# A change to a kernel

A Trainium2 kernel in Tile for eight cores. Each change is traced through the code before it is run; then its result is given, and at the end why.

## The inputs

From the reference program:

~~~python
kernel_name = 'mk_seq_preln_d1_jaxref_r4_e4cb5b'
~~~

The reference program's inputs, by name, type and shape, before any split over the cores:

~~~text
L0_attn_x: bfloat16 [8, 1024, 256]
L0_attn_ln1_g: bfloat16 [256]
L0_attn_ln1_b: bfloat16 [256]
L0_attn_ln2_g: bfloat16 [256]
L0_attn_ln2_b: bfloat16 [256]
L0_attn_Wr: bfloat16 [256, 256]
L0_attn_Ww: bfloat16 [256, 256]
L0_attn_Wk: bfloat16 [256, 256]
L0_attn_Wv: bfloat16 [256, 256]
L0_attn_Wo: bfloat16 [256, 256]
L0_attn_time_decay: bfloat16 [256]
L0_attn_time_first: bfloat16 [256]
L0_attn_Wkey: bfloat16 [1024, 256]
L0_attn_Wval: bfloat16 [256, 1024]
L0_attn_Wrec: bfloat16 [256, 256]
L0_ffn_expert_sel: bfloat16 [32, 256]
L0_ffn_keys: bfloat16 [32, 256, 128]
L0_ffn_values: bfloat16 [32, 128, 256]
~~~

## The kernel

This version passes the check below.

~~~python
import math
from contextlib import ExitStack
import concourse.bass as bass
import concourse.tile as tile
from concourse import mybir
from concourse.masks import make_identity
AF = mybir.ActivationFunctionType
ALU = mybir.AluOpType
BF = mybir.dt.bfloat16
F32 = mybir.dt.float32
S, D, F, NE, P = 1024, 256, 1024, 32, 128
EPS = 1e-5
LN_SCALE = 2.0 ** -37
WKV_EPS = 1e-8
TMAX = 256
TILES = [1, 2, 2, 2, 1]
STARTS = [0, 1, 3, 5, 7]
NCH = len(TILES)
LEAD = 2
MOE = "abcdefgh"[:NCH]
NWARM = 160
ORDER = (
    "0000000000XX0010000000XX01111WW1110WWW0000WWWWWWWWWW01111010000100100000011WW11W00022210022111W11000"
    "0002112002W22W002000W00W11W1111000WWWWW2211111113022WWWWW2000W00021111W12220001021121112200000003111"
    "1000003130114112210011001100002211211122200131111000000a111112a33a2311233a22aaa221111a333a33a2a1112a"
    "222222a11311113333a111aa222231a11333333a2aa22224aaa23aa33aa333122bbb4b2222b33333bb44b222bbbb22223223"
    "33332222233344bbb3333bbb222222bb34bbbb222bbbb222bba44222244bb22bbbb244222444bbb332bbb22bbbbb44444444"
    "bbbbbbbbbbbb4444bbc33c33344bc4c44333ccc4434444333ccc3333444433cccccc333cc333333334cccccc4c4333ccc333"
    "3ccc3333cb3ccc334443344cccccc444c34344444444cccc3444ccccccccccc444ccc4dd444dc4444dd444dddddc44dddddd"
    "ddddddddd444ddddddddddddddddddddddddddddd44cddddddeedeeeedeeeeeeeeeeeeeeeeeeeedeeeeeee"
)
CHOICE = (
    "xWr=A xWv=A n100=V tx00=V tx01=V db0=P db1=V mn0=V rw0=V n200=P oo0=P ty00=A "
    "ty01=A kx00=A kk00=P kx02=A kk02=P kx04=A kk04=P kx06=A kk06=V mr0=P oa0=V yc0=A "
    "gc0=V gc4=A gc8=A gc12=A gc16=V gc20=A gc24=A gc28=A n110=A n111=P tx10=V tx11=V "
    "mn1=V rw1=V n210=A n211=P oo1=P ty10=A ty11=A kx10=A kk10=P kx12=A kk12=V kx14=A "
    "kk14=P kx16=A kk16=P mr1=V oa1=V n310=A n311=P yc1=A sg1=P sm1_2=P sm1_4=V sm1_8=P "
    "sm1_10=P sm1_14=V sm1_16=V sm1_20=P sm1_22=V sm1_26=V sm1_28=V n120=P n121=P tx20=A tx21=A mn2=V "
    "rw2=P n220=P n221=P oo2=P ty20=A ty21=A kx20=A kk20=A kx22=A kk22=P kx24=A kk24=P "
    "kx26=A kk26=A mr2=V oa2=V n320=V n321=A yc2=V sg2=V sm2_2=P sm2_4=V sm2_8=P sm2_10=V "
    "sm2_14=V sm2_16=V sm2_20=V sm2_22=P sm2_26=V sm2_28=V n130=A n131=P tx30=A tx31=A mn3=V rw3=V "
    "n230=V n231=A oo3=P ty30=A ty31=A kx30=A kk30=P kx32=A kk32=V kx34=A kk34=P kx36=A "
    "kk36=A mr3=V oa3=V n330=P n331=V yc3=V sg3=P sm3_2=V sm3_4=V sm3_8=V sm3_10=V sm3_14=V "
    "sm3_16=V sm3_20=V sm3_22=V sm3_26=V sm3_28=V n140=A tx40=A tx41=A mn4=V rw4=P n240=V oo4=V "
    "ty40=A ty41=A kx40=A kk40=A kx42=A kk42=V kx44=A kk44=A kx46=V kk46=V mr4=V oa4=P "
    "n340=A yc4=A sg4=V sm4_4=V sm4_8=V sm4_16=V sm4_20=V sm4_28=V "
)
def input_shard_spec():
    return {"L0_attn_x": (("core_a", "core_b", "hbm"), None, None)}
def kernel(tc, ins, outs):
    nc = tc.nc
    out = outs[0]
    x = ins["L0_attn_x"]
    PSUM = bass.MemoryType.PSUM
    with ExitStack() as es:
        def pool(name, bufs, **kw):
            return es.enter_context(tc.tile_pool(name=name, bufs=bufs, **kw))
        const = pool("const", 1)
        work = pool("work", 1)
        small = pool("small", 6)
        scp = pool("scp", 4)
        krp = pool("krp", 4)
        gbp = pool("gbp", 8)
        dram = pool("dram", 1, space=bass.MemoryType.DRAM)
        psAs = [pool(f"psA{i}", n, space=PSUM) for i, n in enumerate((2, 2, 1))]
        psS = pool("psS", 2, space=PSUM)
        psO = pool("psO", 1, space=PSUM)
        nc.scalar.preload_act_table_set("natural_log_exp_and_others")
        ident = const.tile([P, P], BF, name="ident")
        make_identity(nc, ident[:])
        xt = [const.tile([P, TILES[c], D], BF, name=f"x{c}") for c in range(NCH)]
        def loadx(eng, c):
            eng.dma_start(out=xt[c][:], in_=x[0, STARTS[c] * P:(STARTS[c] + TILES[c]) * P, :].rearrange("(n p) d -> p n d", p=P))
        NV = 5
        colb = const.tile([P, NV, 2], BF, name="colb")
        colf = const.tile([P, NV, 2], F32, name="colf")
        def loadcol(eng, i, key):
            eng.dma_start(out=colb[:, i, :], in_=ins[key][:].rearrange("(h p) -> p h", p=P))
        def cvt(i, n):
            return nc.gpsimd.tensor_copy(colf[:, i:i + n, :], colb[:, i:i + n, :])
        g1, b1, tdec, g2, b2 = (colf[:, i, :] for i in range(NV))
        def loadT(name, key, rows, cols):
            t = const.tile([P, cols // P, rows], BF, name=name)
            nc.sync.dma_start_transpose(out=t[:], in_=ins[key][:, :])
            return t
        loadx(nc.sync, 0)
        loadcol(nc.scalar, 0, "L0_attn_ln1_g")
        loadcol(nc.scalar, 1, "L0_attn_ln1_b")
        WwT = loadT("WwT", "L0_attn_Ww", D, D)
        WkT = loadT("WkT", "L0_attn_Wk", D, D)
        plain = {}
        for w in ("Wr", "Wv"):
            plain[w] = work.tile([P, 2, D], BF, name={"Wr": "ew2", "Wv": "den2"}[w])
            (nc.scalar if w == "Wr" else nc.sync).dma_start(out=plain[w][:], in_=ins[f"L0_attn_{w}"][:, :].rearrange("(a p) d -> p a d", p=P))
        loadx(nc.sync, 1)
        loadcol(nc.sync, 2, "L0_attn_time_decay")
        loadcol(nc.sync, 3, "L0_attn_ln2_g")
        loadcol(nc.sync, 4, "L0_attn_ln2_b")
        WrT = const.tile([P, 2, D], BF, name="WrT")
        WvT = const.tile([P, 2, D], BF, name="WvT")
        WoT = loadT("WoT", "L0_attn_Wo", D, D)
        WkeyT = loadT("WkeyT", "L0_attn_Wkey", F, D)
        WrecT = loadT("WrecT", "L0_attn_Wrec", D, D)
        loadx(nc.sync, 2)
        WvalT = loadT("WvalT", "L0_attn_Wval", D, F)
        selT = loadT("selT", "L0_ffn_expert_sel", NE, D)
        for c in range(3, NCH):
            loadx(nc.sync, c)
        keys = const.tile([P, 2, NE, P], BF, name="keys")
        vals = const.tile([P, NE, D], BF, name="vals")
        for q in range(4):
            e0 = q * 8
            for h in range(2):
                nc.sync.dma_start(out=keys[:, h, e0:e0 + 8, :],
                                  in_=ins["L0_ffn_keys"][e0:e0 + 8, h * P:(h + 1) * P, :].rearrange("e p f -> p e f"))
            nc.sync.dma_start(out=vals[:, e0:e0 + 8, :],
                              in_=ins["L0_ffn_values"][e0:e0 + 8].rearrange("e f v -> f e v"))
        def cst(name, v):
            t = const.tile([P, 1], F32, name=name)
            nc.vector.memset(t[:], v)
            return t
        c_eps = cst("c_eps", EPS)
        c_eps2 = cst("c_eps2", EPS * EPS)
        dbc = const.tile([P, 2, TMAX], F32, name="dbc")
        decay = const.tile([P, 2], F32, name="decay")
        nc.gpsimd.memset(dbc[:], 1.0)
        def stats(src, tag, out):
            n = src.shape[1]
            mv = small.tile([P, n, 2], F32, name=f"mv{tag}")
            out.append(mv)
            sts = [small.tile([P, 6], F32, name=f"st{tag}{i}") for i in range(n)]
            for i in range(n):
                yield nc.vector.bn_stats(sts[i][:], src[:, i, :])
            for i in range(n):
                yield nc.vector.bn_aggr(mv[:, i, :], sts[i][:])
        def rstd(mv, bias, scale, tag, out):
            r = small.tile([P, mv.shape[1]], F32, name=f"r{tag}")
            out.append(r)
            yield nc.scalar.activation(r[:], mv[:, :, 1], AF.Ln, bias=bias[:], scale=scale)
            yield nc.scalar.activation(r[:], r[:], AF.Exp, scale=-0.5)
        last = {}
        engines = {"V": nc.vector, "P": nc.gpsimd, "A": nc.scalar}
        choice = dict(w.split("=") for w in CHOICE.split())
        def pick(key, default):
            return engines[choice.get(key, default)]
        def affine(eng, dst, src, scale, bias):
            if eng is nc.scalar:
                return eng.activation(dst, src, AF.Identity, bias=bias, scale=scale)
            return eng.tensor_scalar(dst, src, scale, bias, op0=ALU.mult, op1=ALU.add)
        def square(key, dst, src):
            eng = pick(key, "V")
            if eng is nc.scalar:
                return eng.activation(dst, src, AF.Square)
            return eng.tensor_tensor(dst, src, src, op=ALU.mult)
        def relu(key, dst, src):
            eng = pick(key, "A")
            if eng is nc.scalar:
                return eng.activation(dst, src, AF.Relu)
            return eng.tensor_scalar(dst, src, 0.0, None, op0=ALU.max)
        def copy(eng, dst, src):
            return eng.copy(dst, src) if eng is nc.scalar else eng.tensor_copy(dst, src)
        out1s, gbs, yTs, nms = {}, {}, {}, {}
        def normalize(key, dst, src, mv, r):
            n = src.shape[1]
            ks = [f"{key}{i}" for i in range(n)]
            nm = small.tile([P, n], F32, name="nm" + key[:2])
            if all(choice.get(k, "V") == "V" for k in ks):
                yield "C"
            else:
                yield negmr(nm, mv, r)
            for i, k in enumerate(ks):
                eng = pick(k, "V")
                if eng is nc.vector:
                    yield eng.tensor_scalar(dst[:, i, :], src[:, i, :], mv[:, i, 0:1], r[:, i:i + 1],
                                            op0=ALU.subtract, op1=ALU.mult), k
                else:
                    yield affine(eng, dst[:, i, :], src[:, i, :], r[:, i:i + 1], nm[:, i:i + 1]), k
        def negmr(nm, mv, r):
            return nc.vector.scalar_tensor_tensor(nm[:], mv[:, :, 0], -1.0, r, op0=ALU.mult, op1=ALU.mult)
        def one_plus_exp_neg(key, dst, ps, top):
            yield nc.scalar.activation(dst[:], ps[:], AF.Exp, scale=-1.0)
            yield pick(key, "V").tensor_scalar(dst[:], dst[:], top, 1.0, op0=ALU.min, op1=ALU.add), key
        def transpose_to(psA, key, dst, src, g=None, b=None):
            n = src.shape[1]
            ps = psA.tile([P, 2, n * P], BF, name="pa")
            for h in range(2):
                for i in range(n):
                    t = nc.tensor.transpose(ps[:, h, i * P:(i + 1) * P], src[:, i, h * P:(h + 1) * P], ident[:])
                yield t
            if g is None:
                yield copy(pick(key, "A"), dst[:], ps[:]), key
            else:
                for h in range(2):
                    k = f"{key}{h}"
                    yield affine(pick(k, "A"), dst[:, h, :], ps[:, h, :], g[:, h:h + 1], b[:, h:h + 1]), k
        def attn(c):
            NT = TILES[c]
            T = NT * P
            psA = psAs[c % 3]
            z = str(c % 3)
            xc = xt[c]
            res = []
            def wt(name, dt, shape=(P, 2, T)):
                return work.tile(list(shape), dt, name=name + z)
            yield from stats(xc, "1", res)
            mv = res[-1]
            if c == 0:
                yield from rstd(mv, c_eps2, 1.0 + EPS, "r1", res)
                r1 = res[-1]
            else:
                rj = small.tile([P, 2, NT], F32, name="rj")
                yield nc.gpsimd.tensor_scalar(rj[:, 0, :], mv[:, :, 1], 1.0 + EPS, EPS * EPS, op0=ALU.mult, op1=ALU.add)
                yield nc.gpsimd.tensor_scalar(rj[:, 1, :], mv[:, :, 1], EPS, None, op0=ALU.add)
                yield nc.scalar.activation(rj[:], rj[:], AF.Ln)
                yield nc.scalar.activation(rj[:], rj[:], AF.Exp, scale=-0.5)
                r1 = rj[:, 0, :]
                r0 = rj[:, 1, :]
            xn = wt("xn", BF, (P, NT, D))
            yield from normalize(f"n1{c}", xn, xc, mv, r1)
            xnT = wt("xnT", BF)
            if c == 0:
                yield cvt(0, 2)
            yield from transpose_to(psA, f"tx{c}", xnT, xn, g1, b1)
            if c == 0:
                yield nc.scalar.activation(decay[:], colb[:, 2, :], AF.Exp)
                for h in range(2):
                    yield pick(f"db{h}", "P").tensor_scalar(dbc[:, h, :], dbc[:, h, :], decay[:, h:h + 1], None, op0=ALU.mult), f"db{h}"
                yield cvt(3, 2)
            def proj(W):
                ps = psA.tile([P, 2, T], F32, name="pa")
                for h in range(2):
                    for k in range(2):
                        t = nc.tensor.matmul(ps[:, h, :], lhsT=W[:, k, h * P:(h + 1) * P], rhs=xnT[:, k, :],
                                             start=(k == 0), stop=(k == 1))
                return ps, t
            ew = wt("ew", F32)
            psw, t = proj(WwT)
            yield t
            yield nc.scalar.activation(ew[:], psw[:], AF.Exp)
            psk, t = proj(WkT)
            yield t
            yield nc.vector.tensor_tensor(ew[:], psk[:], ew[:], op=ALU.subtract)
            yield nc.scalar.activation(ew[:], ew[:], AF.Exp)
            ek = ew
            den = wt("den", F32)
            num = wt("num", BF)
            last[c] = [(den[:, h, T - 1:T], num[:, h, T - 1:T]) for h in range(2)]
            for h in range(2):
                yield nc.vector.tensor_tensor_scan(den[:, h, :], dbc[:, h, :T], ek[:, h, :], last[c - 1][h][0] if c else 0.0,
                                                   op0=ALU.mult, op1=ALU.add)
            psv, t = proj(WvT)
            yield t
            ev = wt("ev", F32)
            yield nc.vector.scalar_tensor_tensor(ev[:], psv[:], LN_SCALE, ek[:], op0=ALU.mult, op1=ALU.mult)
            psr, t = proj(WrT)
            yield t
            er = wt("er", F32)
            yield from one_plus_exp_neg(f"mn{c}", er, psr, 2.0 ** 40)
            yield nc.vector.scalar_tensor_tensor(er[:], den[:], WKV_EPS, er[:], op0=ALU.add, op1=ALU.mult)
            yield nc.scalar.activation(er[:], er[:], AF.Ln, scale=LN_SCALE)
            for h in range(2):
                yield nc.vector.tensor_tensor_scan(num[:, h, :], dbc[:, h, :T], ev[:, h, :], last[c - 1][h][1] if c else 0.0,
                                                   op0=ALU.mult, op1=ALU.add)
            lb = wt("lb", BF)
            yield nc.scalar.activation(lb[:], er[:], AF.Exp, scale=-1.0)
            rw = wt("rw", BF)
            yield pick(f"rw{c}", "V").tensor_tensor(rw[:], lb[:], num[:], op=ALU.mult), f"rw{c}"
            if c == 0:
                yield from rstd(mv, c_eps, 1.0, "r0", res)
                r0 = res[-1]
            nms[c] = const.tile([P, NT], F32, name=f"nm0_{c}")
            hh = wt("hh", F32, (P, NT, D))
            ps = psA.tile([P, NT, D], F32, name="pa")
            for i in range(NT):
                for k in range(2):
                    t = nc.tensor.matmul(ps[:, i, :], lhsT=rw[:, k, i * P:(i + 1) * P], rhs=WoT[:, k, :],
                                         start=(k == 0), stop=(k == 1))
            yield t
            for i in range(NT):
                yield nc.vector.scalar_tensor_tensor(hh[:, i, :], xc[:, i, :], r0[:, i:i + 1], ps[:, i, :],
                                                     op0=ALU.mult, op1=ALU.add)
            x2 = hh
            yield from stats(x2, "2", res)
            mv2 = res[-1]
            yield from rstd(mv2, c_eps, 1.0, "r2", res)
            r2 = res[-1]
            xn2 = wt("xn", BF, (P, NT, D))
            yield from normalize(f"n2{c}", xn2, x2, mv2, r2)
            yield negmr(nms[c], mv, r0)
            out1 = const.tile([P, NT, D], F32, name=f"out1_{c}")
            yield pick(f"oo{c}", "P").tensor_tensor(out1[:], x2[:], xc[:], op=ALU.add), f"oo{c}"
            x2T = wt("xnT", BF)
            yield from transpose_to(psA, f"ty{c}", x2T, xn2, g2, b2)
            kk = work.tile([P, 8, T], BF, name="kk" + z)
            FG = 2
            for f in range(0, 8, FG):
                ps = psA.tile([P, FG, T], F32, name="pa")
                for j in range(FG):
                    for k in range(2):
                        t = nc.tensor.matmul(ps[:, j, :], lhsT=WkeyT[:, k, (f + j) * P:(f + j + 1) * P], rhs=x2T[:, k, :],
                                             start=(k == 0), stop=(k == 1))
                yield t
                kr = krp.tile([P, FG, T], BF, name="kr" + z)
                yield relu(f"kx{c}{f}", kr[:], ps[:]), f"kx{c}{f}"
                yield square(f"kk{c}{f}", kk[:, f:f + FG, :], kr[:]), f"kk{c}{f}"
            ps = psA.tile([P, NT, D], F32, name="pa")
            for i in range(NT):
                for k in range(2):
                    t = nc.tensor.matmul(ps[:, i, :], lhsT=x2T[:, k, i * P:(i + 1) * P], rhs=WrecT[:, k, :],
                                         start=(k == 0), stop=(k == 1))
            yield t
            rr = wt("ev", F32, (P, NT, D))
            yield from one_plus_exp_neg(f"mr{c}", rr, ps, 2.0 ** 60)
            yield nc.scalar.activation(rr[:], rr[:], AF.Ln)
            yield nc.scalar.activation(rr[:], rr[:], AF.Exp, scale=-1.0)
            pv = psA.tile([P, NT, D], F32, name="pa")
            for i in range(NT):
                for k in range(8):
                    t = nc.tensor.matmul(pv[:, i, :], lhsT=kk[:, k, i * P:(i + 1) * P], rhs=WvalT[:, k, :],
                                         start=(k == 0), stop=(k == 7))
                    if k == 3:
                        yield t
                yield t
            yield nc.vector.tensor_tensor(rr[:], pv[:], rr[:], op=ALU.mult)
            yield pick(f"oa{c}", "V").tensor_tensor(out1[:], rr[:], out1[:], op=ALU.add), f"oa{c}"
            yield from stats(out1, "3", res)
            mv3 = res[-1]
            y = wt("xn", BF, (P, NT, D))
            if c == 0:
                yield nc.vector.tensor_scalar(y[:, 0, :], out1[:, 0, :], mv3[:, 0, 0:1], None, op0=ALU.subtract)
                lv = small.tile([P, 1], F32, name="lv")
                yield nc.scalar.activation(lv[:], mv3[:, :, 1], AF.Ln, bias=c_eps[:])
                nr = small.tile([P, 1], F32, name="nr")
                yield nc.scalar.activation(nr[:], lv[:], AF.Exp, scale=-0.5)
                sd = small.tile([P, 1], F32, name="sd")
                yield nc.scalar.activation(sd[:], lv[:], AF.Exp, scale=0.5)
                yield nc.gpsimd.tensor_scalar(nr[:], nr[:], -1.0, None, op0=ALU.mult)
            else:
                yield from rstd(mv3, c_eps, 1.0, "r3", res)
                r3 = res[-1]
                yield from normalize(f"n3{c}", y, out1, mv3, r3)
            yT = const.tile([P, 2, T], BF, name=f"yT{c}")
            yield from transpose_to(psA, f"yc{c}", yT, y)
            pl = psA.tile([P, NT, NE], F32, name="pa")
            for i in range(NT):
                for k in range(2):
                    t = nc.tensor.matmul(pl[:, i, :], lhsT=yT[:, k, i * P:(i + 1) * P], rhs=selT[:, k, :],
                                         start=(k == 0), stop=(k == 1))
            yield t
            sg = small.tile([P, NT, NE], F32, name="sg")
            yield nc.scalar.activation(sg[:], pl[:], AF.Exp, scale=-1.0 if c else nr[:])
            m8 = small.tile([P, NT, 8], F32, name="m8")
            gt = small.tile([P, NT, NE], BF, name="gt")
            gb = []
            if c == 0:
                yield nc.vector.tensor_scalar(sg[:], sg[:], 1.0, sd[:], op0=ALU.add, op1=ALU.mult)
                yield nc.vector.max(m8[:, 0, :], pl[:, 0, :])
                yield nc.vector.reciprocal(sg[:], sg[:])
            else:
                yield pick(f"sg{c}", "V").tensor_scalar(sg[:], sg[:], 2.0 ** 60, 1.0, op0=ALU.min, op1=ALU.add), f"sg{c}"
                for i in range(NT):
                    yield nc.vector.max(m8[:, i, :], pl[:, i, :])
                yield nc.scalar.activation(sg[:], sg[:], AF.Ln)
                yield nc.scalar.activation(sg[:], sg[:], AF.Exp, scale=-1.0)
            for i in range(NT):
                yield nc.vector.scalar_tensor_tensor(gt[:, i, :], pl[:, i, :], m8[:, i, 3:4], sg[:, i, :],
                                                     op0=ALU.is_ge, op1=ALU.mult)
            out1s[c], gbs[c], yTs[c] = out1, gb, yT
            if c == 0:
                g = const.tile([P, NE, T], BF, name="gb0")
                for q in range(0, NE, 4):
                    pg = psA.tile([P, 4, T], F32, name="pa")
                    for j in range(4):
                        t = nc.tensor.matmul(pg[:, j, :], lhsT=gt[:, 0, q + j:q + j + 1].to_broadcast([P, P]),
                                             rhs=ident[:], start=True, stop=True)
                    yield t
                    gb.append(g[:, q:q + 4, :])
                    yield copy(pick(f"gc{q}", "A"), g[:, q:q + 4, :], pg[:]), f"gc{q}"
            else:
                pg = psA.tile([NE, T], BF, name="pa")
                for i in range(NT):
                    t = nc.tensor.transpose(pg[:, i * P:(i + 1) * P], gt[:, i, :], ident[:])
                yield t
                gT = small.tile([NE, T], BF, name="gT")
                yield nc.vector.tensor_copy(gT[:], pg[:])
                gd = dram.tile([NE, T], BF, name=f"gd{c}")
                yield nc.sync.dma_start(out=gd[:], in_=gT[:])
                for q in range(4):
                    g = gbp.tile([P, 8, T], BF, name="gb")
                    for j in range(0, 8, 512 // T):
                        gb.append(g[:, j:j + 512 // T, :])
                    yield nc.sync.dma_start(out=g[:], in_=gd[q * 8:(q + 1) * 8, :].partition_broadcast(P))
        def moe(c):
            n = TILES[c]
            W = n * P
            G = 512 // W
            yT, gb, out1, nm = yTs[c], gbs[c], out1s[c], nms[c]
            acc = psO.tile([P, n, D], F32, name="acc")
            pend = []
            def keymm(e0):
                ps = psS.tile([P, G, W], F32, name="ps")
                for j in range(G):
                    for k in range(2):
                        t = nc.tensor.matmul(ps[:, j, :], lhsT=keys[:, k, e0 + j, :], rhs=yT[:, k, :],
                                             start=(k == 0), stop=(k == 1))
                yield t
                gsl = gb[e0 // G]
                sc = scp.tile([P, G, W], BF, name="sc")
                if c > 0 and (e0 // G) % 3 != 0:
                    sr = scp.tile([P, G, W], BF, name="sr")
                    yield nc.scalar.activation(sr[:], ps[:], AF.Relu)
                    yield pick(f"sm{c}_{e0}", "V").tensor_tensor(sc[:], sr[:], gsl, op=ALU.mult), f"sm{c}_{e0}"
                else:
                    yield nc.vector.scalar_tensor_tensor(sc[:], ps[:], 0.0, gsl, op0=ALU.max, op1=ALU.mult)
                pend.append((e0, sc))
            def accmm(e0, sc):
                for j in range(G):
                    e = e0 + j
                    for i in range(n):
                        t = nc.tensor.matmul(acc[:, i, :], lhsT=sc[:, j, i * P:(i + 1) * P], rhs=vals[:, e, :],
                                             start=(e == 0 and i == 0), stop=(e == NE - 1), skip_group_check=True)
                return t
            for e0 in range(0, NE, G):
                yield from keymm(e0)
                if len(pend) > LEAD:
                    yield accmm(*pend.pop(0))
            o = const.tile([P, n, D], BF, name=f"o{c}")
            every = const.tile([P, 8, n, D], BF, name=f"every{n}")
            with tc.collective(replica_groups=[list(range(8))], shared_outs=[every[:]], sems=1) as cc:
                (recv,) = cc.sems
                yield "C"
                while pend:
                    yield accmm(*pend.pop(0))
                for i in range(n):
                    yield nc.vector.scalar_tensor_tensor(o[:, i, :], acc[:, i, :], nm[:, i:i + 1], out1[:, i, :],
                                                         op0=ALU.add, op1=ALU.add)
                inc = cc.remote_dma_broadcast_einops(every[:], o[:], remote_sem=recv, repeat="R p n d -> S p R n d")
                cc.wait_inc(recv, inc, acquire=[every[:]])
            yield "C"
            r0 = STARTS[c] * P
            for i in range(n):
                for r in range(0, 8, 4):
                    eng = nc.scalar if c == NCH - 1 and r else nc.sync
                    t = eng.dma_start(out=out[r:r + 4, r0 + i * P:r0 + (i + 1) * P, :].rearrange("r p d -> p r d"),
                                      in_=every[:, r:r + 4, i, :])
            yield t
        def weights():
            for w, dst in (("Wr", WrT), ("Wv", WvT)):
                ps = psS.tile([P, 2, D], BF, name="ps")
                for k in range(2):
                    for a in range(2):
                        t = nc.tensor.transpose(ps[:, k, a * P:(a + 1) * P], plain[w][:, a, k * P:(k + 1) * P], ident[:])
                yield t
                yield copy(pick("x" + w, "V"), dst[:], ps[:]), "x" + w
        def warm():
            wps = psO.tile([P, P], F32, name="acc")
            for _ in range(NWARM):
                yield nc.tensor.matmul(wps[:], lhsT=ident[:], rhs=ident[:], start=True, stop=True)
        streams = {}
        def step(z):
            if z not in streams:
                streams[z] = warm() if z == "W" else weights() if z == "X" else moe(MOE.index(z)) if z in MOE else attn(int(z))
            return next(streams[z], None)
        E = mybir.EngineType
        cnt = {}
        with tc.manual_schedule(engines={E.PE, E.Activation, E.DVE, E.Pool, E.SP}):
            for z in ORDER:
                t = step(z)
                cnt[z] = cnt.get(z, -1) + 1
                tag = t[1] if isinstance(t, tuple) else "-"; t = t[0] if isinstance(t, tuple) else t; lastn = lastn if t is not None and type(t) is str else t.ins.name; print("OPMAP", z, cnt[z], lastn, tag, flush=True)
        for z in "X" + "".join(map(str, range(NCH))) + MOE:
            assert step(z) is None
~~~

## The check

Each version is built for the chip and then run in the instruction-level simulator with its race detector on. The run must end, and the outputs must be finite and agree with the reference within bounds. A version can fail by a data race, a semaphore race, a deadlock, NaN or inf, wrong values, a read of memory that it has not written, or a refusal by the build. The simulator fills memory that was never written with NaN and refuses most reads of bytes that still belong to an earlier tile. Tile gives a tile its slot at its first write; tiles of one tag take their slots in the order in which the code first writes them, while other ready work may be reordered; a deadlock over slots is found when the kernel is built.

## Change 1, to the kernel above

~~~diff
--- before.py
+++ after.py
@@ -4,6 +4,9 @@
 import concourse.tile as tile
 from concourse import mybir
 from concourse.masks import make_identity
+from concourse.libnrt import PhysicalAddress as PA
+from concourse.kernels.custom_comms.operand import get_peer_info
+PAS = {}
 AF = mybir.ActivationFunctionType
 ALU = mybir.AluOpType
 BF = mybir.dt.bfloat16
@@ -434,8 +437,22 @@
                 for i in range(n):
                     yield nc.vector.scalar_tensor_tensor(o[:, i, :], acc[:, i, :], nm[:, i:i + 1], out1[:, i, :],
                                                          op0=ALU.add, op1=ALU.add)
-                inc = cc.remote_dma_broadcast_einops(every[:], o[:], remote_sem=recv, repeat="R p n d -> S p R n d")
-                cc.wait_inc(recv, inc, acquire=[every[:]])
+                if c < NCH - 1:
+                    inc = cc.remote_dma_broadcast_einops(every[:], o[:], remote_sem=recv, repeat="R p n d -> S p R n d")
+                    cc.wait_inc(recv, inc, acquire=[every[:]])
+                else:
+                    for arm in tc.SwitchCoreId(engines=[mybir.EngineType.Pool], n=128):
+                        rank = arm.logical % 8
+                        base = arm.logical - rank
+                        pas = {PA.from_phys(k).to_logical(): PA.from_phys(k) for k in range(128)} if not PAS else PAS
+                        PAS.update(pas)
+                        peer = get_peer_info(arm.pa, PAS[base])
+                        cc.remote_dma(every[:, rank], o[:], remote_sem=recv, pid=peer.peer_pid, routing_id=peer.peer_routing_id,
+                                      dma_engine_mask=peer.peer_dma_mask)
+                        inc = 0
+                        if rank == 0:
+                            inc = sum(bin(get_peer_info(PAS[base + q], arm.pa).peer_dma_mask).count("1") for q in range(8))
+                            cc.wait_inc(recv, inc, acquire=[every[:]])
             yield "C"
             r0 = STARTS[c] * P
             for i in range(n):
@@ -462,11 +479,8 @@
                 streams[z] = warm() if z == "W" else weights() if z == "X" else moe(MOE.index(z)) if z in MOE else attn(int(z))
             return next(streams[z], None)
         E = mybir.EngineType
-        cnt = {}
         with tc.manual_schedule(engines={E.PE, E.Activation, E.DVE, E.Pool, E.SP}):
             for z in ORDER:
-                t = step(z)
-                cnt[z] = cnt.get(z, -1) + 1
-                tag = t[1] if isinstance(t, tuple) else "-"; t = t[0] if isinstance(t, tuple) else t; lastn = lastn if t is not None and type(t) is str else t.ins.name; print("OPMAP", z, cnt[z], lastn, tag, flush=True)
+                step(z)
         for z in "X" + "".join(map(str, range(NCH))) + MOE:
             assert step(z) is None
~~~

### Trace

1. The diff, hunk by hunk.
 - Imports: `PhysicalAddress as PA`, `get_peer_info` and a module dict `PAS` are added. No memory is touched.
 - `moe`: for `c < NCH - 1` the broadcast and its wait stay. For `c == 4` they become a Pool switch of 128 arms. Each arm sends `o` into `every[:, rank]` of one peer, and the wait on `recv` sits under `if rank == 0`. Touched: `o4`, the tile named `every1`, and the single semaphore `recv`.
 - Tail: `cnt` and the `OPMAP` print go, leaving `step(z)`.

2. Tail hunk. The removed line computed `tag` and `lastn`, and read `t.ins.name` for printing. `streams` still advances once per character of `ORDER`, and the final `assert step(z) is None` remains. No instruction and no wait goes with it. Closed.

3. Imports and `PAS`. At the first arm `PAS` is empty, so `{PA.from_phys(k).to_logical(): PA.from_phys(k) for k in range(128)}` is built; later arms reuse it. Reads are `PAS[base]` and `PAS[base + q]` with q from 0 to 7. For arm.logical = 0, base = 0 and the keys are 0 to 7; for 77, rank = 5 and base = 72; for 127, rank = 7 and base = 120. If `to_logical` covers 0 to 127 one to one, every key exists. The body of `to_logical` is left out, so this rests on its name.

4. Shapes. For c = 4, n = `TILES[4]` = 1. `o` is [128, 1, 256] bf16, 512 bytes per partition. `every` is [128, 8, 1, 256], 4096 bytes per partition. `every[:, rank]` has shape [128, 1, 256], equal to `o`, with partitions in dim 0 and a contiguous 512-byte run. Rank 7 covers bytes 3584 to 4095, inside the tile. Both sides are SBUF and bf16, so no cast or PSUM operand appears. Closed for shape and bounds.

5. Who receives? The old call used `repeat="R p n d -> S p R n d"`: each of eight senders R delivered to each of eight receivers S. The new call uses `peer = get_peer_info(arm.pa, PAS[base])`. The target is always the core with logical number `base`, which is rank 0 of the group of eight.
 - Rank 0: sends to itself, slot 0 of rank 0.
 - Rank 3: sends to rank 0, slot 3.
 - Rank 7: sends to rank 0, slot 7.
 After all arms, rank 0's `every` has slots 0 to 7 written. Ranks 1 to 7 receive nothing, not even their own slot, since the local copy that `S == R` gave before is gone too.

6. Semaphore on rank 0. `inc` sums the bits of `peer_dma_mask` over q = 0 to 7, with `get_peer_info(PAS[base + q], arm.pa)`; on rank 0 `arm.pa` is that base core. These are the same sender and receiver pairs the eight sends use, each with its mask passed as `dma_engine_mask`. If each engine in the mask posts one increment, the wait counts exactly all eight transfers. The Trainium skill states that each participating engine's last descriptor is a strongly ordered +1, and that only the full count means all data landed; waiting for the full sum of all eight fits that. Whether `remote_dma` posts one per mask bit is in its unseen body. Could an early sender fill the count for a late one? Not when the wait asks for the total. No finding.

7. Semaphore on ranks 1 to 7. Nobody increments their `recv`, and their arms set `inc = 0` without a wait. No wait is left without an increment, so no hang comes from these lines.

8. What reads `every` afterwards? The output loop stands outside the switch and outside any rank test:
 `t = eng.dma_start(out=out[r:r + 4, ...], in_=every[:, r:r + 4, i, :])`.
 For c = 4 it runs with i = 0: r = 0 on `nc.sync`, r = 4 on `nc.scalar`. It runs on all eight cores. On rank 0 the bytes came from step 5 and `acquire=[every[:]]` orders them. On ranks 1 to 7, which write filled slots 0 to 3 and 4 to 7? None.

9. What lies in those bytes? The tile comes from `const`, bufs = 1, with name `f"every{n}"`. The names over c = 0 to 4 are `every1`, `every2`, `every2`, `every2`, `every1`. So chunk 4's tile takes the slot of chunk 0's `every1`, which chunk 0's broadcast filled on all cores. Chunk 0 covers rows 0 to 127, chunk 4 rows 896 to 1023 (`STARTS[4]` = 7). On ranks 1 to 7 the output DMAs therefore read 4096 bytes per partition that the new tile never received and that chunk 0's tile last wrote. If the read were permitted, rows 896 to 1023 would get chunk 0's finite results, wrong by far more than rounding.

10. Does `shared_outs=[every[:]]` write the bytes? It names the output to the collective and orders its reuse among peers. Nothing printed stores data through it; the data moved only through the broadcast. It can satisfy dependency tracking at build time, so the build need not object, yet the memory stays unwritten on seven cores.

11. Could the check look at rank 0 only? `input_shard_spec` shards only `L0_attn_x`; `out` has no shard entry, and the other four chunks still deliver all data to all cores and write it everywhere. A rank-0-only comparison would hide wrong values, but the read in step 8 still runs on the simulated ranks 1 to 7. How many ranks the check compares is not printed.

12. Remaining places. Reuse on rank 0: peers' writes into `every1` must follow chunk 0's output DMAs; the sends remain inside `tc.collective` with the same `shared_outs`, which carries the readiness handshake. `o4` is written by VectorE before the Pool arms read it, inside the same dependency tracking. The self-send on rank 0 and a wait placed in only some arms depend on builder bodies that are left out. No certain fault is shown there.

13. Weighing. The one fault that needs no special schedule is steps 5, 8 and 9: seven of eight cores read an `every1` tile that nobody wrote, in a slot still holding chunk 0's tile. Under the stated check that read should be refused before values are compared; stale finite values are the next possibility, and a rank-0-only check is the main way to a pass. The forecast is a read of another tile's data on ranks 1 to 7.

Verdict before the run: it reads memory that it has not written, or goes out of bounds (chance of passing: 24 in 100).

### Result

The version read memory that it had not written, or went out of bounds.

~~~text
concourse.bass_interp.WorkerFailure: Worker process crashed during simulation: 2 (exit code 1), 3 (exit code 1), 4 (exit code 1), 6 (exit code 1), 7 (exit code 1), 8 (exit code 1)
Worker 2 raised RuntimeError: Attempt to read data for sbuf tensor every1_2174 (id: 354) accessed memory that's potentially conflicting with
- every1_972 (line 431, id: 164)
(The other workers' errors are in this exception's `raised`, and on stderr.)
~~~

## Why change 1 failed

Another version passed the same check. Against the failing version:

~~~diff
--- before.py
+++ after.py
@@ -52,6 +52,7 @@
     return {"L0_attn_x": (("core_a", "core_b", "hbm"), None, None)}
 def kernel(tc, ins, outs):
     nc = tc.nc
+    E = mybir.EngineType
     out = outs[0]
     x = ins["L0_attn_x"]
     PSUM = bass.MemoryType.PSUM
@@ -441,7 +442,7 @@
                     inc = cc.remote_dma_broadcast_einops(every[:], o[:], remote_sem=recv, repeat="R p n d -> S p R n d")
                     cc.wait_inc(recv, inc, acquire=[every[:]])
                 else:
-                    for arm in tc.SwitchCoreId(engines=[mybir.EngineType.Pool], n=128):
+                    for arm in tc.SwitchCoreId(engines=[E.Pool, E.SP, E.Activation], n=128):
                         rank = arm.logical % 8
                         base = arm.logical - rank
                         pas = {PA.from_phys(k).to_logical(): PA.from_phys(k) for k in range(128)} if not PAS else PAS
@@ -453,14 +454,18 @@
                         if rank == 0:
                             inc = sum(bin(get_peer_info(PAS[base + q], arm.pa).peer_dma_mask).count("1") for q in range(8))
                             cc.wait_inc(recv, inc, acquire=[every[:]])
+                            store(c, n, every)
             yield "C"
+            if c < NCH - 1:
+                store(c, n, every)
+            yield "C"
+        def store(c, n, every):
             r0 = STARTS[c] * P
             for i in range(n):
                 for r in range(0, 8, 4):
                     eng = nc.scalar if c == NCH - 1 and r else nc.sync
-                    t = eng.dma_start(out=out[r:r + 4, r0 + i * P:r0 + (i + 1) * P, :].rearrange("r p d -> p r d"),
-                                      in_=every[:, r:r + 4, i, :])
-            yield t
+                    eng.dma_start(out=out[r:r + 4, r0 + i * P:r0 + (i + 1) * P, :].rearrange("r p d -> p r d"),
+                                  in_=every[:, r:r + 4, i, :])
         def weights():
             for w, dst in (("Wr", WrT), ("Wv", WvT)):
                 ps = psS.tile([P, 2, D], BF, name="ps")
@@ -478,7 +483,6 @@
             if z not in streams:
                 streams[z] = warm() if z == "W" else weights() if z == "X" else moe(MOE.index(z)) if z in MOE else attn(int(z))
             return next(streams[z], None)
-        E = mybir.EngineType
         with tc.manual_schedule(engines={E.PE, E.Activation, E.DVE, E.Pool, E.SP}):
             for z in ORDER:
                 step(z)
~~~

For `c == 4` every arm sends `o` only to `PAS[base]`, the rank 0 core, and only `if rank == 0` calls `cc.wait_inc(recv, inc, acquire=[every[:]])`. The output loop after the switch still runs on every core and reads `every[:, r:r + 4, i, :]`. On ranks 1 to 7 nothing has written that tile, and the read is not held back for want of data: a read after the join waits for the largest count that any arm announced, and the join pads the other arms up to that count. Its name `every1` comes from `f"every{n}"` with n = 1, and chunk 0 uses the same name in the one-buffer pool `const`, so the bytes still belong to chunk 0's tile. The message names this pair: a read of `every1_2174` conflicts with `every1_972`. The deciding rule, that such a read is refused, is the check's own.

The repair adds `store(c, n, every)` inside the `rank == 0` arm, keeps the common call only for `c < NCH - 1`, and adds SP and Activation to the switch because they issue these DMAs. This cures it: the other seven cores no longer read the tile. In the original kernel the broadcast filled all eight slots on every core.

By the code, seven cores of a chip would store bytes chunk 4 never delivered to them into rows 896 to 1023 of `out` (not run on a chip); whether that spoils the result depends on whose `out` is used, which is not printed.

The trace in hindsight. The forecast was right. Steps 5, 8 and 9 decided it: only `base` receives, every core reads, and the slot is chunk 0's; the message names both `every1` tiles. Step 7's account is short: no peer increments `recv` on ranks 1 to 7, yet the output DMAs after the join do wait there, for rank 0's total, and no hang follows because the join pads the other arms up to it. Step 6's one increment per mask bit and step 3's `to_logical` rested on bodies left out, as step 12 says of the arm-only wait; since the passing version keeps the lines of all three, its pass raises no objection to them in the simulator. Step 11's doubt about a rank-0-only comparison is partly answered: the passing version leaves the other cores' rows 896 to 1023 unstored, so the check accepts that.

To carry over. When a broadcast is replaced by sends to one core, check that every later read of the receive tile runs only on that core, above all where the tile's name reuses an earlier tile's slot.
